# A change to a kernel

A Trainium2 kernel in raw Bass. Each change is traced through the code before it is run; then its result is given, and at the end why.

## The kernel

This version passes the check below. Parts that the changes do not touch are left out, as marked.

~~~python
import concourse.bass as bass
from concourse import mybir
from concourse.alu_op_type import AluOpType as ALU
from contextlib import ExitStack
F32 = mybir.dt.float32
F32R = mybir.dt.float32r
BF16 = mybir.dt.bfloat16
I32 = mybir.dt.int32
U32 = mybir.dt.uint32
ACT = mybir.ActivationFunctionType
AX = mybir.AxisListType
def gnn_and_routed_ffn(nc, x, adj, W1, b1, W3, b3, Wf, bf, gate_w, EW1, EW2, EW3, out):
    P = nc.NUM_PARTITIONS
    N, D = x.shape
    E, _, H = EW1.shape
    KD = D // P
    KH = H // P
    NT = N // P
    CT = 4
    NC = NT // CT
    CW = CT * P
    TOPK = 2
    TILES = (TOPK * N + E * (P - 1)) // P
    EPS = 1e-5
    HW = 512
    RING = 3
    YR = 3
    assert TILES % YR == 0 and NT * E == P and KD == 2
    table = nc.dram_tensor("ffn_in_rows", (N + P, D), F32).ap()
    ctx = ExitStack()
    with ctx:
        def sem(name):
            return ctx.enter_context(nc.semaphore(name))
        KB = 1024
        arena = ctx.enter_context(nc.sbuf_tensor("arena", [P, 202 * KB // 4], F32))
        base = 16512
        def at(name, shape, dtype, kb):
            return nc.alloc_sbuf_tensor_at(name, shape, dtype, offset=base + int(kb * KB))
        adj_s = at("adj_s", [P, NT, N], F32, 0)
        x_in = at("x_in", [P, NT, D], F32, 112)
        Z = at("Z", [P, 2, NT, D], F32R, 128)
        z2 = at("z2", [P, NT, D], F32, 160)
# ... lines 43 to 57 left out
        EWS = 12 * H
# ... lines 59 to 66 left out
        def sb(name, shape, dt):
            return ctx.enter_context(nc.sbuf_tensor(name, shape, dt))
# ... lines 69 to 82 left out
        def cut(*shape):
            n = 1
            for s in shape:
                n *= s
            v = route[:, used[0]:used[0] + n]
            used[0] += n
            if len(shape) == 1:
                return v
            names = " ".join("abcd"[:len(shape)])
            return v.rearrange(f"p ({names}) -> p {names}", **dict(zip("abcd", shape)))
        stats = sb("stats", [P, CT, 6], F32)
        mv = sb("mv", [P, CT, 2], F32)
        std = sb("std", [P, CT], F32)
        rstd = sb("rstd", [P, CT], F32)
        m8 = cut(CT, E)
        ix8 = cut(CT, E).bitcast(U32)
# ... lines 99 to 129 left out
        bank = [ctx.enter_context(nc.psum_tensor(f"bank{i}", [P, HW], F32)) for i in range(8)]
# ... lines 131 to 140 left out
        def token_bank(c, i):
            return (sm + acc[c % 2])[i]
        def oh_slot(c, n):
            m = 2 * CT * c + n
            four = c >= NC - 2
            used = m - 1 if not four or (c == NC - 2 and n < 2) else m - 3
            q, mask, s3 = (oh_q, oh_m, oh_s) if not four or n % 4 < 2 else (oh_q2, oh_m2, oh_s2)
            return q[:, n % 2, :], mask[:, n % 2, :], s3[:, n % 2, :], used
# ... lines 149 to 153 left out
        s_zero = sem("s_zero")
        s_x = [sem(f"s_x_in{g}") for g in range(NC)]
        s_w1 = sem("s_W1_in")
        s_w = sem("s_weights_in")
# ... lines 158 to 162 left out
        s_var = sem("s_var")
        s_xn = sem("s_xn")
        s_xtp = sem("s_xT_psum")
        s_xt = sem("s_xT")
# ... lines 167 to 218 left out
        SLOTS = [NT + (10 if c == NC - 2 else 2) for c in range(NC)]
        HOT = [[NT + k for k in ((10, 10, 11, 11, 12, 12, 13, 13) if c == NC - 2 else (3, 4, 6, 7, 9, 10, 12, 13))]
               for c in range(NC)]
        STEPS = HOT[-1][-1] + 2
        S1 = NC * NT
        block = ctx.enter_context(nc.Block())
        def static(v):
            return isinstance(v, int)
        def expert_load(sp, e, n):
            w = (EW1, EW3, EW2)[n]
            k = (KD, KD, KH)[n]
            one = w[bass.ds(e, 1), :, :].rearrange("o (k p) d -> p (o k) d", k=k)
            sp.dma_start(w_raw[:, n, :].rearrange("p (k d) -> p k d", k=k), one).then_inc(s_raw[n], 16)
        def ew_part(buf, n, lo):
            o = buf * EWS
            if n == 2:
                return ew[:, o + 8 * H + 2 * H * lo:o + 8 * H + 2 * H * (lo + 1)]
            v = ew[:, o + 4 * H * lo:o + 4 * H * (lo + 1)].rearrange("p (k d) -> p k d", k=KD)
            return v[:, :, n * H:(n + 1) * H]
        def raw_part(n):
            raw = w_raw[:, n, :]
            return raw if n == 2 else raw.rearrange("p (k d) -> p k d", k=KD)
        def plan_of(engine, j):
            v = engine.value_load(te_i[0:1, bass.ds(j, 1)], min_val=0, max_val=12 * E * E - 1)
            return v % E, v // E % E, v // (E * E) % 4, v // (4 * E * E)
        def refill(engine, plan, n, third):
            e, _, _, fill = plan
            for buf in range(2):
                with engine.If(fill == buf + 1):
                    third(e + 1, buf, n)
        @block.sync
        def _(sp):
            xv = x.rearrange("(t p) d -> p t d", p=P)
            adj_rows = adj.rearrange("(t p) n -> t p n", p=P)
            def x_load(g):
                sp.dma_start(x_in[:, CT * g:CT * (g + 1), :], xv[:, CT * g:CT * (g + 1), :]).then_inc(s_x[g], 16)
            def weight_load(i, w, done):
                sp.dma_start(Wg[:, i, :, :], w.rearrange("(k p) d -> p k d", p=P)).then_inc(done, 16)
# ... lines 257 to 275 left out
            def residual(c):
                sp.dma_start(x_res[:, :, :], xv[:, CT * c:CT * (c + 1), :]).then_inc(s_xres, 16)
# ... lines 278 to 302 left out
        def _(pool):
            own = [0]
            def settle(ins):
                own[0] += 1
                ins.then_inc(s_pool, 1)
                pool.wait_ge(s_pool, own[0])
            settle(nc.gpsimd.memset(ident[:, :], 0.0))
            nc.gpsimd.affine_select(out=ident[:, :], in_=ident[:, :], compare_op=ALU.not_equal, fill=1.0, base=0,
                                    pattern=[[-1, P]], channel_multiplier=1).then_inc(s_const, 1)
            nc.gpsimd.memset(zero_rows[:, :], 0.0).then_inc(s_const, 1)
            settle(nc.gpsimd.memset(ones_b[:, :], 1.0))
            settle(nc.gpsimd.affine_select(out=tri[:, :], in_=ones_b[:, :], compare_op=ALU.is_gt, fill=0.0, base=0,
                                           pattern=[[1, P]], channel_multiplier=-1))
            nc.gpsimd.iota(iota[:, :], pattern=[[1, P]], base=0, channel_multiplier=0,
                           allow_small_or_imprecise_dtypes=True)
            nc.gpsimd.iota(pcol[:, :], pattern=[[0, 1]], base=0, channel_multiplier=1,
                           allow_small_or_imprecise_dtypes=True)
            nc.gpsimd.iota(vcol[:, :], pattern=[[-P, NT]], base=N, channel_multiplier=-1,
                           allow_small_or_imprecise_dtypes=True).then_inc(s_const, 1)
            settle(nc.gpsimd.memset(m_run[:, :, :], 0.0))
            settle(nc.gpsimd.memset(eq_q[:, :], 1.0))
            settle(nc.gpsimd.affine_select(out=eq_q[:, :], in_=eq_q[:, :], compare_op=ALU.is_ge, fill=0.0, base=0,
                                           pattern=[[-NT, E]], channel_multiplier=1))
            settle(nc.gpsimd.affine_select(out=eq_q[:, :], in_=eq_q[:, :], compare_op=ALU.is_ge, fill=0.0,
                                           base=NT - 1, pattern=[[NT, E]], channel_multiplier=-1)
                   )
            settle(nc.gpsimd.tensor_copy(kq[:, :], pcol[:, :]))
            for e in range(1, E):
                m = nc.gpsimd.tensor_scalar(wt[:, 0:1], pcol[:, :], float(NT * e), float(-NT), ALU.is_ge, ALU.mult)
                settle(m)
                last = nc.gpsimd.tensor_tensor(kq[:, :], kq[:, :], wt[:, 0:1], ALU.add)
                if e < E - 1:
                    settle(last)
            last.then_inc(s_const, 1)
            def split(e, n):
                pool.wait_ge(s_raw[n], 16 * (e + 1))
                nc.gpsimd.tensor_scalar(ew_part(e, n, 0), raw_part(n), 1.0, 0.0, ALU.mult, ALU.add).then_inc(s_whi, 1)
                pool.wait_ge(s_whi, 3 * e + n + 1)
                nc.gpsimd.tensor_tensor(ew_part(e, n, 1), raw_part(n), ew_part(e, n, 0).bitcast(F32),
                                        ALU.subtract).then_inc(s_ew, 1)
            pool.wait_ge(s_lo, S1 + 2 * NT)
            split(0, 0)
            split(0, 1)
            pool.wait_ge(s_lo, S1 + 3 * NT)
            split(0, 2)
            pool.wait_ge(s_lo, 2 * S1)
            for n in range(3):
                split(1, n)
            pool.wait_ge(s_slots, 1)
            pool.wait_ge(s_zero, 32)
            pool.wait_ge(s_xn1st, 16 * NC)
            pool.wait_ge(s_x1st, 16 * NC)
            for j in range(TILES):
                if j >= YR:
                    pool.wait_ge(s_xg[j % YR], 16 * (j // YR))
                nc.gpsimd.indirect_dma_start(
                    out=xg[:, j, :], out_offset=None, in_=table[:, :],
                    in_offset=bass.IndirectOffsetOnAxis(ap=idx[:, j:j + 1], axis=0),
                    bounds_check=N + P - 1).then_inc(s_xg[j % YR], 16)
            def wait_now(which, value):
                pool.wait_ge(which, value)
                pool.sem_inc(s_alone, 1)
            def add_rows(j, u):
                wait_now(s_y, j + 1)
                if not (static(j) and j == 0):
                    wait_now(s_sc, 16 * j)
                nc.gpsimd.indirect_dma_start(
                    out=out[:, :], out_offset=bass.IndirectOffsetOnAxis(ap=idx_st[:, u, :], axis=0),
                    in_=y_st[:, u, :], in_offset=None, bounds_check=N + P - 1,
                    compute_op=ALU.add).then_inc(s_sc, 16)
            for u in range(YR):
                add_rows(u, u)
            pool.wait_ge(s_te, 1)
            with nc.gpsimd.Fori(1, TILES // YR) as i:
                for u in range(YR):
                    j = i * YR + u
                    with nc.gpsimd.If(plan_of(nc.gpsimd, j)[2] == 1):
                        add_rows(j, u)
            for u in range(YR):
                pool.wait_ge(s_xg[u], 16 * (TILES // YR))
            total = nc.gpsimd.value_load(te_i[0:1, TILES + 1:TILES + 2], min_val=E, max_val=TILES)
            pool.wait_ge(s_sc, 16 * total)
        @block.scalar
        def _(act):
            def roots(n):
                act.wait_ge(s_var, n)
                nc.scalar.activation(std[:, :], mv[:, :, 1], ACT.Sqrt).then_inc(s_sqrt, 1)
            def x_T(t):
                act.wait_ge(s_xtp, t + 1)
                if t >= 2:
                    act.wait_ge(s_zp, t - 1)
                nc.scalar.copy(xT[:, t % 2, :, :], x_p[t % 2][:, 0:D].rearrange("p (k n) -> p k n", k=KD)
                               ).then_inc(s_xt, 1)
            def z1_hi(t):
                act.wait_ge(s_zp, t + 1)
                nc.scalar.copy(Z[:, 0, t, :], sm[t % 2][:, 0:D]).then_inc(s_zhi, 1)
            def hi_of_block(s):
                layer, c, jb = s // S1, s % S1 // NT, s % NT
                blk = adj_s[:, CT * c:CT * (c + 1), jb * P:(jb + 1) * P]
                dst = ring[:, s % RING, 0, :].rearrange("p (i n) -> p i n", i=CT)
                if s >= RING:
                    act.wait_ge(s_mm, s - RING + 1)
                if layer == 0:
                    act.wait_ge(s_tp, s + 1)
                    src = tp[s % 2][:, :].rearrange("p (i n) -> p i n", i=CT)
                    nc.scalar.copy(dst, src).then_inc(s_hi, 1)
                    nc.scalar.copy(blk, src).then_inc(s_adjT, 1)
                else:
                    nc.scalar.copy(dst, blk).then_inc(s_hi, 1)
            def hidden(layer, c):
                n = layer * NC + c
                act.wait_ge(s_mm, NT * (n + 1))
                if layer == 0 and c == 0:
                    act.wait_ge(s_zero, 32)
                    act.wait_ge(s_bf, 1)
                if n >= 2:
                    if n - 2 < NC:
                        act.wait_ge(s_z2p, CT * (n - 1))
                    else:
                        act.wait_ge(s_up, CT * (n - 1 - NC))
                for f in range(KD):
                    last = nc.scalar.activation(hT[:, n % 2, f, :], acc[n % 2][f][:, :], ACT.Relu,
                                                bias=bT[:, layer, f:f + 1])
                last.then_inc(s_h, 1)
            def z_hi(t):
                act.wait_ge(s_z2, t + 1)
                act.wait_ge(s_mm, S1 - NT + t + 1)
                nc.scalar.copy(Z[:, 0, t, :], z2[:, t, :]).then_inc(s_zhi, 1)
            def token_work(c, k):
                if k in (3, 4):
                    for i in (2 * k - 6, 2 * k - 5):
                        act.wait_ge(s_up, CT * c + i + 1)
                        if c >= 1:
                            act.wait_ge(s_x1st, 16 * c)
                        nc.scalar.activation(x1[:, i, :], token_bank(c, i)[:, 0:D], ACT.Tanh).then_inc(s_th, 1)
                if k == 7:
                    roots(NC + c + 1)
                if k in (10, 11):
                    for i in (2 * k - 20, 2 * k - 19):
                        act.wait_ge(s_xtp, NT + CT * c + i + 1)
                        nc.scalar.copy(xT[:, i, :, :],
                                       token_bank(c, i)[:, 0:D].rearrange("p (k n) -> p k n", k=KD)).then_inc(s_xt, 1)
                if k == NT:
                    act.wait_ge(s_dlt, c + 1)
                    nc.scalar.activation(ex[:, :], dlt[:, :], ACT.Exp).then_inc(s_exp, 1)
                for n in range(2 * CT):
                    if k == HOT[c][n] + 1:
                        _, mask, s3, _ = oh_slot(c, n)
                        act.wait_ge(s_mask, 2 * CT * c + n + 1)
                        for a in range(2):
                            last = nc.scalar.activation(s3[:, (a + 1) * P:(a + 2) * P], mask, ACT.Copy, scale=whi[:, a, n:n + 1].bitcast(F32))
                        last.then_inc(s_ohw, 1)
            roots(1)
            x_T(0)
            roots(2)
            x_T(1)
            z1_hi(0)
            for s in range(2 * S1):
                layer, c, jb = s // S1, s % S1 // NT, s % NT
                if s == S1:
                    act.wait_ge(s_adjT, S1)
                hi_of_block(s)
                if s == CT:
                    act.wait_ge(s_const, 2)
                    for rows in (table, out):
                        act.dma_start(rows[N:N + P, :], zero_rows[:, :]).then_inc(s_zero, 16)
                if s < NT - 1:
                    if s < NT - 2:
                        x_T(s + 2)
                    z1_hi(s + 1)
                if s in (2, 6):
                    roots(3 + s // 6)
                if jb == 1 and s > NT:
                    n = s // NT - 1
                    hidden(n // NC, n % NC)
                if layer == 0 and c == NC - 1 and 2 <= jb < NT - CT + 2:
                    z_hi(jb - 2)
                if layer == 1 and c == 0 and 5 <= jb < 5 + CT:
                    z_hi(NT - CT + jb - 5)
                if layer == 1 and c >= 2:
                    token_work(c - 2, NT + jb)
                if layer == 1 and c >= 1:
                    token_work(c - 1, jb)
            hidden(1, NC - 1)
            for k in range(NT):
                token_work(NC - 2, NT + k)
                token_work(NC - 1, k)
            for k in range(NT, STEPS):
                token_work(NC - 1, k)
            act.wait_ge(s_exp, NC)
            nc.scalar.activation(dlt[:, :], ex[:, :], ACT.Silu).then_inc(s_alone, 1)
            def xe_hi(j):
                act.wait_ge(s_xep, j + 1)
                if not (static(j) and j == 0):
                    act.wait_ge(s_ab, 2 * j)
                nc.scalar.copy(xeT[:, 0, :, :], xe_p[:, 0:D].rearrange("p (k n) -> p k n", k=KD)).then_inc(s_xehi, 1)
            def y_out(j, u):
                act.wait_ge(s_yp, j + 1)
                if not static(j) or j >= YR:
                    act.wait_ge(s_sc, 16 * (j - YR + 1))
                nc.scalar.copy(idx_st[:, u, :], idx[:, bass.ds(j, 1)])
                nc.scalar.activation(y_st[:, u, :], y_p[:, 0:D], ACT.Copy,
                                     scale=wt[:, bass.ds(j, 1)]).then_inc(s_y, 1)
            def third_hi(e, buf, n):
                act.wait_ge(s_raw[n], 16 * (e + 1))
                nc.scalar.copy(ew_part(buf, n, 0), raw_part(n)).then_inc(s_whi, 1)
            def tile(j, u, plan=None):
                for h in range(2):
                    if plan:
                        refill(nc.scalar, plan, h, third_hi)
                    act.wait_ge(s_ab, 2 * j + h + 1)
                    if not (static(j) and j == 0):
                        act.wait_ge(s_he, 2 * j + h - 1)
                    nc.scalar.activation(sil[:, h, :], up_p[h][:, :], ACT.Silu).then_inc(s_sil, 1)
                if not (static(j) and j == TILES - 1):
                    xe_hi(j + 1)
                if not (static(j) and j == 0):
                    y_out(j - 1, (u - 1) % YR)
                for h in range(2):
                    act.wait_ge(s_hep, 2 * j + h + 1)
                    nc.scalar.copy(heT[:, 0, CT * h:CT * (h + 1), :],
                                   heT_p[h][:, :].rearrange("p (k n) -> p k n", k=CT)).then_inc(s_hehi, 1)
            def guarded(j, u):
                plan = plan_of(nc.scalar, j)
                with nc.scalar.If(plan[2] == 1):
                    tile(j, u, plan)
                with nc.scalar.If(plan[2] == 2):
                    y_out(j - 1, (u - 1) % YR)
                refill(nc.scalar, plan, 2, third_hi)
            xe_hi(0)
            act.wait_ge(s_te, 1)
            tile(0, 0)
            act.wait_ge(s_ew, 6)
            for u in range(1, YR):
                plan = plan_of(nc.scalar, u)
                tile(u, u, plan)
                refill(nc.scalar, plan, 2, third_hi)
            with act.Fori(1, TILES // YR) as i:
                for u in range(YR):
                    guarded(i * YR + u, u)
            with nc.scalar.If(plan_of(nc.scalar, TILES)[2] == 2):
                y_out(TILES - 1, YR - 1)
        @block.vector
        def _(dve):
            own = [0]
            def settle(ins):
                own[0] += 1
                ins.then_inc(s_dve, 1)
                dve.wait_ge(s_dve, own[0])
            def stats_of(src, tiles):
                for i in tiles:
                    last = nc.vector.bn_stats(stats[:, i, :], src(i))
                settle(last)
            def spread():
                for i in range(CT):
                    last = nc.vector.bn_aggr(mv[:, i, :], stats[:, i, :])
                settle(last)
                nc.vector.tensor_scalar(mv[:, :, 1], mv[:, :, 1], EPS, None, ALU.add).then_inc(s_var, 1)
            def roots(n):
                dve.wait_ge(s_sqrt, n)
                settle(nc.vector.reciprocal(rstd[:, :], std[:, :]))
            def x_norm(g):
                dve.wait_ge(s_x[g], 16)
                stats_of(lambda i: x_in[:, CT * g + i, :], range(CT))
                spread()
                roots(g + 1)
                for i in range(CT):
                    v = x_in[:, CT * g + i, :]
                    last = nc.vector.tensor_scalar(v, v, mv[:, i, 0:1], rstd[:, i:i + 1], ALU.subtract, ALU.mult)
                last.then_inc(s_xn, 1)
            def z1_lo(t):
                dve.wait_ge(s_zhi, t + 1)
                nc.vector.tensor_tensor(Z[:, 1, t, :], sm[t % 2][:, 0:D], Z[:, 0, t, :].bitcast(F32),
                                        ALU.subtract).then_inc(s_zlo, 1)
            def lo_of_block(s):
                layer, c, jb = s // S1, s % S1 // NT, s % NT
                if layer == 0:
                    dve.wait_ge(s_adjT, s + 1)
                else:
                    dve.wait_ge(s_hi, s + 1)
                hi = ring[:, s % RING, 0, :].bitcast(F32).rearrange("p (i n) -> p i n", i=CT)
                lo = ring[:, s % RING, 1, :].rearrange("p (i n) -> p i n", i=CT)
                src = adj_s[:, CT * c:CT * (c + 1), jb * P:(jb + 1) * P]
                nc.vector.tensor_tensor(lo, src, hi, ALU.subtract).then_inc(s_lo, 1)
            def z_lo(t):
                dve.wait_ge(s_zhi, NT + t + 1)
                nc.vector.tensor_tensor(Z[:, 1, t, :], z2[:, t, :], Z[:, 0, t, :].bitcast(F32),
                                        ALU.subtract).then_inc(s_zlo, 1)
            def z2_out(t):
                dve.wait_ge(s_z2p, t + 1)
                nc.vector.tensor_copy(z2[:, t, :], sm[t % 2][:, 0:D]).then_inc(s_z2, 1)
            def bc(v, n):
                return v.unsqueeze(len(v.shape)).to_broadcast(list(v.shape) + [n])
            def mark(ins):
                own[0] += 1
                return ins.then_inc(s_dve, 1)
            def marked():
                dve.wait_ge(s_dve, own[0])
            def tile_counts(n):
                tq = tmp_j[:, 0:2 * E].rearrange("p (a e) -> p a e", a=2)
                if n == 0:
                    dve.wait_ge(s_cnt, 1)
                    mark(nc.vector.tensor_scalar(cnt_i[:, :], cnt_p, float(P - 1), None, ALU.add))
                    mark(nc.vector.memset(end[:, :], 1.0))
                if n == 1:
                    marked()
                    mark(nc.vector.tensor_scalar(cnt_i[:, :], cnt_i[:, :], P.bit_length() - 1, None,
                                                 ALU.logical_shift_right))
                if n == 2:
                    marked()
                    settle(nc.vector.tensor_copy(cnt[:, :], cnt_i[:, :]))
                    mark(nc.vector.tensor_scalar(tl[:, 1, :], cnt[:, :], 1.0, None, ALU.max))
                if n == 3:
                    marked()
                    settle(nc.vector.tensor_tensor_scan(cnt[:, :], end[:, :], tl[:, 1, :], 0.0, ALU.mult, ALU.add))
                    mark(nc.vector.tensor_copy(end[:, :], cnt[:, :]))
                if n == 4:
                    marked()
                    settle(nc.vector.tensor_tensor(tl[:, 0, :], end[:, :], tl[:, 1, :], ALU.subtract))
                    for a in range(2):
                        mark(nc.vector.tensor_tensor(tq[:, a, :], tl[:, a, :], eq_q[:, :], ALU.mult))
                if n == 5:
                    marked()
                    mark(nc.vector.tensor_reduce(sq[:, :], tq, AX.X, ALU.add))
                if n == 6:
                    marked()
                    mark(nc.vector.tensor_scalar(sq[:, 0:1], sq[:, 0:1], kq[:, :], 1.0, ALU.add, ALU.add))
                    mark(nc.vector.tensor_tensor(sq[:, 1:2], kq[:, :], sq[:, 1:2], ALU.is_lt))
                if n == 7:
                    marked()
                    settle(nc.vector.tensor_scalar(sq[:, 0:1], sq[:, 0:1], sq[:, 1:2], -1.0, ALU.mult, ALU.add))
                    settle(nc.vector.tensor_scalar(sel[:, 0:TILES], iota[:, 0:TILES], sq[:, 0:1], None,
                                                   ALU.is_equal))
            def one_hot(c, n):
                m = 2 * CT * c + n
                t = CT * c + n % CT
                if n == 0:
                    dve.wait_ge(s_qs, c + 1)
                q, mask, s3, mapped = oh_slot(c, n)
                if c == NC - 2 and n in (2, 3):
                    dve.wait_ge(s_mm, 2 * S1)
                elif mapped > 0:
                    dve.wait_ge(s_inf, mapped)
                nc.vector.tensor_scalar(q, iota[:, :], qf[:, n:n + 1], None, ALU.is_equal)
                nc.vector.tensor_scalar(mask, iota[:, :], sf[:, n:n + 1], None, ALU.is_equal).then_inc(s_mask, 1)
                nc.vector.tensor_scalar(s3[:, 0:P], iota[:, :], sf[:, n:n + 1], vcol[:, t:t + 1],
                                        ALU.is_equal, ALU.mult).then_inc(s_oh, 1)
                if c == NC - 1:
                    tile_counts(n)
            def token_work(c, k):
                for i in {4: (0, 1), 5: (2,), 6: (3,)}.get(k, ()):
                    dve.wait_ge(s_th, CT * c + i + 1)
                    dve.wait_ge(s_xres, 16 * (c + 1))
                    nc.vector.tensor_tensor(x1[:, i, :], x1[:, i, :], x_res[:, i, :], ALU.add).then_inc(s_x1, 1)
                    dve.wait_ge(s_x1, CT * c + i + 1)
                    stats_of(lambda i: x1[:, i, :], [i])
                if k == 6:
                    spread()
                if k == 8:
                    roots(NC + c + 1)
                if k in (8, 9):
                    for i in (2 * k - 16, 2 * k - 15):
                        nc.vector.tensor_scalar(xn1[:, i, :], x1[:, i, :], mv[:, i, 0:1], rstd[:, i:i + 1],
                                                ALU.subtract, ALU.mult).then_inc(s_xn1, 1)
                if k == NT - 2:
                    dve.wait_ge(s_gate, CT * (c + 1))
                    g = gate_p.rearrange("p (i e) -> p i e", e=E)
                    for i in range(CT):
                        last = nc.vector.max(out=m8[:, i, :], in_=g[:, i, :])
                    settle(last)
                    for i in range(CT):
                        last = nc.vector.max_index(out=ix8[:, i, :], in_max=m8[:, i, :], in_values=g[:, i, :])
                    settle(last)
                    nc.vector.tensor_tensor(dlt[:, :], m8[:, :, 1], m8[:, :, 0], ALU.subtract).then_inc(s_dlt, 1)
                    nc.vector.tensor_copy(idxf[:, :, :], ix8[:, :, 0:2].rearrange("p i k -> p k i")).then_inc(s_idxf, 1)
                if k == NT - 1:
                    dve.wait_ge(s_idxf, c + 1)
                    io = iota[:, 0:E].unsqueeze(1).to_broadcast([P, 2 * CT, E])
                    ohv = oh[:, :, :, :].rearrange("p k i e -> p (k i) e")
                    settle(nc.vector.tensor_tensor(ohv, io, bc(idxf.rearrange("p k i -> p (k i)"), E), ALU.is_equal))
                    if c >= 1:
                        settle(nc.vector.tensor_copy(m_run[:, 0, :], m_run[:, CT, :]))
                    mb = m_bf[:, 0, :].rearrange("p (i e) -> p i e", e=E)
                    settle(nc.vector.tensor_tensor(mb, oh[:, 0, :, :], oh[:, 1, :, :], ALU.add))
                    for i in range(CT):
                        settle(nc.vector.tensor_tensor(m_run[:, i + 1, :], m_run[:, i, :], mb[:, i, :], ALU.add))
                    nc.vector.tensor_copy(m_bf[:, 2, 0:E], m_run[:, CT, :])
                    nc.vector.tensor_copy(m_bf[:, 1, :].rearrange("p (i e) -> p i e", e=E),
                                          m_run[:, 0:CT, :]).then_inc(s_m, 1)
                if k == SLOTS[c]:
                    dve.wait_ge(s_pos, c + 1)
                    for k2 in range(2):
                        last = nc.vector.tensor_tensor(ohpos[:, k2, :, :], oh[:, k2, :, :],
                                                       pos_p.rearrange("p (i e) -> p i e", e=E), ALU.mult)
                    settle(last)
                    settle(nc.vector.tensor_reduce(posk[:, :, :], ohpos[:, :, :, :], AX.X, ALU.add))
                    dve.wait_ge(s_exp, c + 1)
                    nc.vector.tensor_scalar(wk[:, 1, :], ex[:, :], 1.0, None, ALU.add)
                    settle(nc.vector.scalar_tensor_tensor(
                        out=gsl[:, :], in0=idxf.rearrange("p k i -> p (k i)"), scalar=float(N),
                        in1=posk.rearrange("p k i -> p (k i)"), op0=ALU.mult, op1=ALU.add))
                    shift = P.bit_length() - 1
                    nc.vector.reciprocal(wk[:, 0, :], wk[:, 1, :])
                    nc.vector.tensor_scalar(qi[:, :], gsl[:, :], shift, None, ALU.logical_shift_right)
                    settle(nc.vector.tensor_scalar(si[:, :], gsl[:, :], P - 1, None, ALU.bitwise_and))
                    nc.vector.tensor_tensor(wk[:, 1, :], ex[:, :], wk[:, 0, :], ALU.mult)
                    nc.vector.tensor_copy(qf[:, :], qi[:, :])
                    settle(nc.vector.tensor_copy(sf[:, :], si[:, :]))
                    wkf = wk.rearrange("p k i -> p (k i)")
                    settle(nc.vector.tensor_copy(whi[:, 0, :], wkf))
                    nc.vector.tensor_tensor(whi[:, 1, :], wkf, whi[:, 0, :].bitcast(F32),
                                            ALU.subtract).then_inc(s_qs, 1)
                for n in range(2 * CT):
                    if k == HOT[c][n]:
                        one_hot(c, n)
            def split_bf():
                dve.wait_ge(s_w, 7 * 16)
                sign = bf_sign[:, :]
                nc.vector.tensor_scalar(one_rows[:, :], iota[0:2, :], 0.0, 1.0, ALU.mult, ALU.add)
                nc.vector.tensor_scalar(sign, pcol[0:2, :], -2.0, 1.0, ALU.mult, ALU.add)
                settle(nc.vector.tensor_copy(bf_hi[:, :], bf_in[:, :]))
                settle(nc.vector.tensor_scalar(bf_hi[:, :], bf_hi[:, :].bitcast(F32), sign, None, ALU.mult))
                nc.vector.scalar_tensor_tensor(out=bf_parts[:, :], in0=bf_in[:, :], scalar=pcol[0:2, :],
                                               in1=bf_hi[:, :].bitcast(F32), op0=ALU.mult, op1=ALU.add).then_inc(s_bf, 1)
            dve.wait_ge(s_const, 3)
            x_norm(0)
            x_norm(1)
            z1_lo(0)
            for s in range(2 * S1):
                layer, c, jb = s // S1, s % S1 // NT, s % NT
                if s == S1:
                    dve.wait_ge(s_adjT, S1)
                lo_of_block(s)
                if s < NT - 1:
                    z1_lo(s + 1)
                if s in (2, 6):
                    x_norm(2 + s // 6)
                if s == NT - 2:
                    dve.wait_ge(s_const, 4)
                    split_bf()
                if layer == 0 and c >= 1 and jb in (3, 4):
                    z2_out(CT * (c - 1) + 2 * jb - 6)
                    z2_out(CT * (c - 1) + 2 * jb - 5)
                if layer == 1 and c == 0 and jb in (3, 4):
                    z2_out(NT - CT + 2 * jb - 6)
                    z2_out(NT - CT + 2 * jb - 5)
                if layer == 0 and c == NC - 1 and 2 <= jb < NT - CT + 2:
                    z_lo(jb - 2)
                if layer == 1 and c == 0 and 5 <= jb < 5 + CT:
                    z_lo(NT - CT + jb - 5)
                if layer == 1 and c >= 2:
                    token_work(c - 2, NT + jb)
                if layer == 1 and c >= 1:
                    token_work(c - 1, jb)
            for k in range(NT):
                token_work(NC - 2, NT + k)
                token_work(NC - 1, k)
            for k in range(NT, STEPS):
                token_work(NC - 1, k)
            dve.wait_ge(s_inf, 2 * NT)
            nc.vector.tensor_copy(info[:, 0, :], info_p[:, 0:P]).then_inc(s_sel, 1)
            settle(nc.vector.tensor_copy(info[:, 1, :], info_p[:, P:2 * P]))
            nc.vector.tensor_tensor(info[:, 1, :], info[:, 1, :], info_p[:, 2 * P:3 * P], ALU.add).then_inc(s_sel, 1)
            dve.wait_ge(s_selp, 1)
            pad = tmp_j[:, 640:640 + TILES]
            settle(nc.vector.tensor_scalar(pad, sel_p, 0.0, pcol[:, :], ALU.is_equal, ALU.mult))
            nc.vector.scalar_tensor_tensor(out=idx[:, :], in0=pad, scalar=float(N), in1=sel_p,
                                           op0=ALU.add, op1=ALU.subtract).then_inc(s_slots, 1)
            dve.wait_ge(s_selp, 2)
            nc.vector.tensor_copy(wt[:, :], wt_p)
            TU = TILES + 1
            cmp = tmp_j[0:1, 16:16 + TU * (E - 1)].rearrange("p (j e) -> p j e", e=E - 1)
            te, use, fill, wk_t = (te_f[:, a, :] for a in range(4))
            ej = end[0:1, 0:E - 1].unsqueeze(1).to_broadcast([1, TU, E - 1])
            settle(nc.vector.tensor_tensor(cmp, ej, bc(iota[0:1, 0:TU], E - 1), ALU.is_le))
            nc.vector.tensor_scalar(use, iota[0:1, 0:TU], end[0:1, E - 1:E], None, ALU.is_lt)
            nc.vector.tensor_scalar(wk_t, iota[0:1, 0:TU], end[0:1, E - 1:E], 2.0, ALU.is_equal, ALU.mult)
            settle(nc.vector.tensor_reduce(te, cmp, AX.X, ALU.add))
            nc.vector.tensor_tensor(use, use, wk_t, ALU.add)
            nc.vector.memset(fill[:, 0:1], 0.0)
            settle(nc.vector.tensor_scalar(te_i[:, 0:TU], te, 1.0, None, ALU.add))
            nc.vector.tensor_tensor(fill[:, 1:TU], te[:, 1:TU], te[:, 0:TU - 1], ALU.subtract)
            nc.vector.tensor_scalar(wk_t, te, float(E - 2), None, ALU.is_le)
            settle(nc.vector.tensor_scalar(te_i[:, 0:TU], te_i[:, 0:TU], 1, None, ALU.bitwise_and))
            settle(nc.vector.tensor_tensor(fill, fill, wk_t, ALU.mult))
            settle(nc.vector.tensor_copy(wk_t, te_i[:, 0:TU]))
            settle(nc.vector.scalar_tensor_tensor(out=fill, in0=wk_t, scalar=1.0, in1=fill,
                                                  op0=ALU.add, op1=ALU.mult))
            settle(nc.vector.scalar_tensor_tensor(out=fill, in0=fill, scalar=4.0, in1=use,
                                                  op0=ALU.mult, op1=ALU.add))
            settle(nc.vector.tensor_scalar(fill, fill, float(E), None, ALU.mult))
            settle(nc.vector.tensor_tensor(fill[:, 1:TU], fill[:, 1:TU], te[:, 0:TU - 1], ALU.add))
            settle(nc.vector.scalar_tensor_tensor(out=te_i[:, 0:TU], in0=fill, scalar=float(E), in1=te,
                                                  op0=ALU.mult, op1=ALU.add))
            nc.vector.tensor_copy(te_i[:, TU:TU + 1], end[0:1, E - 1:E]).then_inc(s_te, 1)
            def row_copy(j, u, i):
                dve.wait_ge(s_xg[u], 16 * (i + 1))
                if not (static(j) and j == 0):
                    dve.wait_ge(s_xep, j)
                nc.vector.tensor_copy(xs[:, :], xg[:, bass.ds(j, 1), :].rearrange("p o d -> p (o d)")).then_inc(s_xs, 1)
            def xe_lo(j):
                dve.wait_ge(s_xehi, j + 1)
                nc.vector.tensor_tensor(xeT[:, 1, :, :], xe_p[:, 0:D].rearrange("p (k n) -> p k n", k=KD),
                                        xeT[:, 0, :, :].bitcast(F32), ALU.subtract).then_inc(s_xelo, 1)
            def third_lo(e, buf, n):
                dve.wait_ge(s_whi, 3 * e + n + 1)
                nc.vector.tensor_tensor(ew_part(buf, n, 1), raw_part(n), ew_part(buf, n, 0).bitcast(F32),
                                        ALU.subtract).then_inc(s_ew, 1)
            def tile(j, u, i, plan=None):
                if not (static(j) and j == TILES - 1):
                    row_copy(j + 1, (u + 1) % YR, i + (u + 1) // YR)
                if plan:
                    refill(nc.vector, plan, 0, third_lo)
                for h in range(2):
                    dve.wait_ge(s_sil, 2 * j + h + 1)
                    if not (static(j) and j == 0):
                        dve.wait_ge(s_hep, 2 * j)
                    nc.vector.tensor_tensor(he[:, h * HW:(h + 1) * HW], sil[:, h, :], up_p[2 + h][:, :],
                                            ALU.mult).then_inc(s_he, 1)
                if plan:
                    refill(nc.vector, plan, 1, third_lo)
                if not (static(j) and j == TILES - 1):
                    xe_lo(j + 1)
                for h in range(2):
                    dve.wait_ge(s_hehi, 2 * j + h + 1)
                    nc.vector.tensor_tensor(heT[:, 1, CT * h:CT * (h + 1), :],
                                            heT_p[h][:, :].rearrange("p (k n) -> p k n", k=CT),
                                            heT[:, 0, CT * h:CT * (h + 1), :].bitcast(F32),
                                            ALU.subtract).then_inc(s_helo, 1)
            def guarded(j, u, i):
                plan = plan_of(nc.vector, j)
                with nc.vector.If(plan[2] == 1):
                    tile(j, u, i, plan)
                refill(nc.vector, plan, 2, third_lo)
            dve.wait_ge(s_te, 1)
            row_copy(0, 0, 0)
            xe_lo(0)
            tile(0, 0, 0)
            dve.wait_ge(s_ew, 6)
            for u in range(1, YR):
                plan = plan_of(nc.vector, u)
                tile(u, u, 0, plan)
                refill(nc.vector, plan, 2, third_lo)
            with dve.Fori(1, TILES // YR - 1) as i:
                for u in range(YR):
                    guarded(i * YR + u, u, i)
            for u in range(YR):
                guarded(TILES - YR + u, u, TILES // YR - 1)
        @block.tensor
        def _(pe):
            pe.wait_ge(s_const, 3)
            pe.wait_ge(s_w1, 16)
            def x_T(t):
                pe.wait_ge(s_xn, t // CT + 1)
                if t >= 2:
                    pe.wait_ge(s_xt, t - 1)
                for k in range(KD):
                    last = nc.tensor.transpose(x_p[t % 2][:, k * P:(k + 1) * P], x_in[:, t, k * P:(k + 1) * P],
                                               ident[:, :])
                last.then_inc(s_xtp, 1)
            def z1_rows(t):
                pe.wait_ge(s_xt, t + 1)
                if t >= 2:
                    pe.wait_ge(s_zlo, t - 1)
                for k in range(KD):
                    last = nc.tensor.matmul(sm[t % 2][:, 0:D], xT[:, t % 2, k, :], Wg[:, 0, k, :],
                                            start=(k == 0), stop=(k == KD - 1))
                last.then_inc(s_zp, 1)
            def transpose_block(s):
                c, jb = s // NT, s % NT
                if jb == 0:
                    for par in range(2):
                        pe.wait_ge(s_adj[par], 16 * (CT * (c + 1) // 2))
                if s >= 2:
                    pe.wait_ge(s_adjT, s - 1)
                for i in range(CT):
                    last = nc.tensor.transpose(tp[s % 2][:, i * P:(i + 1) * P],
                                               adj_s[:, CT * c + i, jb * P:(jb + 1) * P], ident[:, :])
                last.then_inc(s_tp, 1)
            def product(s):
                n, jb = s // NT, s % NT
                pe.wait_ge(s_lo, s + 1)
                if n == 0:
                    pe.wait_ge(s_zlo, jb + 1)
                if n == NC:
                    pe.wait_ge(s_zlo, NT + jb + 1)
                if jb == 0 and n >= 2:
# ... lines 890 to 901 left out
            def z2_rows(t):
                c = t // CT
                pe.wait_ge(s_h, c + 1)
                if t >= 2:
                    pe.wait_ge(s_z2, t - 1)
                for k in range(KD):
                    last = nc.tensor.matmul(sm[t % 2][:, 0:D], hT[:, c % 2, k, (t % CT) * P:(t % CT + 1) * P],
                                            Wg[:, 1, k, :], start=(k == 0), stop=(k == KD - 1))
                last.then_inc(s_z2p, 1)
            def slot_map(c, n):
                m = 2 * CT * c + n
                pe.wait_ge(s_oh, m + 1)
                pe.wait_ge(s_ohw, m + 1)
                q, _, s3, _ = oh_slot(c, n)
                nc.tensor.matmul(info_p[:, 0:3 * P], q, s3, start=(m == 0),
                                 stop=(m == 2 * NT - 1)).then_inc(s_inf, 1)
# ... lines 918 to 986 left out
            def rows_T(j):
                pe.wait_ge(s_xs, j + 1)
                if not (static(j) and j == 0):
                    pe.wait_ge(s_xelo, j)
                for k in range(KD):
                    last = nc.tensor.transpose(xe_p[:, k * P:(k + 1) * P], xs[:, k * P:(k + 1) * P], ident[:, :])
                last.then_inc(s_xep, 1)
            def three(out_ap, k0, k1, stat, w_at):
                for k in range(k0, k1):
                    for sl, wl in ((0, 0), (0, 1), (1, 0)):
                        last = nc.tensor.matmul(out_ap, stat[:, sl, k, :], w_at(k, wl),
                                                start=(k == k0 and sl == wl == 0), stop=(k == k1 - 1 and sl == 1))
                return last
            def up_from(j, buf):
                for h in range(2):
                    if not (static(j) and j == 0):
                        pe.wait_ge(s_he, 2 * j - 1 + h)
                    for m in range(2):
                        o = buf * EWS + m * H + h * HW
                        last = three(up_p[2 * m + h][:, :], 0, KD, xeT,
                                     lambda k, lo: ew[:, o + 4 * H * lo + 2 * H * k:][:, 0:HW])
                    last.then_inc(s_ab, 1)
            def down_from(buf):
                o = buf * EWS + 8 * H
                three(y_p[:, 0:D], 0, KH, heT, lambda k, lo: ew[:, o + 2 * H * lo + D * k:][:, 0:D]).then_inc(s_yp, 1)
            def up(j, e):
                pe.wait_ge(s_ew, 3 * e + 2)
                pe.wait_ge(s_xelo, j + 1)
                side = e % 2
                for buf in range(2):
                    with nc.tensor.If(side == buf):
                        up_from(j, buf)
            def down(j, e):
                pe.wait_ge(s_ew, 3 * e + 3)
                pe.wait_ge(s_helo, 2 * j + 2)
                if not (static(j) and j == 0):
                    pe.wait_ge(s_y, j)
                if static(e):
                    down_from(e % 2)
                    return
                side = e % 2
                for buf in range(2):
                    with nc.tensor.If(side == buf):
                        down_from(buf)
            def hidden_T(j):
                for h in range(2):
                    pe.wait_ge(s_he, 2 * j + h + 1)
                    for k in range(CT):
                        last = nc.tensor.transpose(heT_p[h][:, k * P:(k + 1) * P],
                                                   he[:, (CT * h + k) * P:(CT * h + k + 1) * P], ident[:, :])
                    last.then_inc(s_hep, 1)
            def outputs_before(j, plan):
                with nc.tensor.If(plan[2] > 0):
                    down(j - 1, plan[1])
            def middle(j, plan, last=False):
                outputs_before(j, plan)
                following = plan_of(nc.tensor, j + 1)
                with nc.tensor.If(plan[2] == 1):
                    hidden_T(j)
                with nc.tensor.If(following[2] == 1):
                    up(j + 1, following[0])
                    if last:
                        pe.wait_ge(s_xelo, TILES)
                    else:
                        rows_T(j + 2)
                return following
# ... lines 1053 to 1072 left out
_INS = ['x', 'adj', 'L0_gnn_W1', 'L0_gnn_b1', 'L0_gnn_W3', 'L0_gnn_b3', 'L0_gnn_Wf', 'L0_gnn_bf', 'L0_ffn_gate_w',
        'L0_ffn_W1', 'L0_ffn_W2', 'L0_ffn_W3']
def kernel(**inputs):
# ... lines 1076 to 1080 left out
    for name in _INS:
        a = np.ascontiguousarray(inputs[name])
        arrays[f"in_{name}"] = a
        args.append(nc.dram_tensor(f"in_{name}", a.shape, mybir.dt.from_np(a.dtype), kind="ExternalInput").ap())
    n, d = inputs['x'].shape
    o = nc.dram_tensor("out_0", (n + nc.NUM_PARTITIONS, d), F32, kind="ExternalOutput").ap()
# ... lines 1087 to 1090 left out
~~~

## The check

Each version is built for the chip and then run in the instruction-level simulator with its race detector on. The run must end, and the outputs must be finite and agree with the reference within bounds. A version can fail by a data race, a semaphore race, a deadlock, NaN or inf, wrong values, a read of memory that it has not written, or a refusal by the build. The simulator fills memory that was never written with NaN and refuses most reads of bytes that still belong to an earlier tile.

## Change 1, to the kernel above

~~~diff
--- before.py
+++ after.py
@@ -454,7 +454,6 @@
                         last.then_inc(s_ohw, 1)
             roots(1)
             x_T(0)
-            roots(2)
             x_T(1)
             z1_hi(0)
             for s in range(2 * S1):
@@ -462,6 +461,8 @@
                 if s == S1:
                     act.wait_ge(s_adjT, S1)
                 hi_of_block(s)
+                if s < NT - CT and s % CT == 2:
+                    roots(2 + s // CT)
                 if s == CT:
                     act.wait_ge(s_const, 2)
                     for rows in (table, out):
@@ -470,8 +471,6 @@
                     if s < NT - 2:
                         x_T(s + 2)
                     z1_hi(s + 1)
-                if s in (2, 6):
-                    roots(3 + s // 6)
                 if jb == 1 and s > NT:
                     n = s // NT - 1
                     hidden(n // NC, n % NC)
@@ -561,15 +560,19 @@
             def roots(n):
                 dve.wait_ge(s_sqrt, n)
                 settle(nc.vector.reciprocal(rstd[:, :], std[:, :]))
-            def x_norm(g):
-                dve.wait_ge(s_x[g], 16)
-                stats_of(lambda i: x_in[:, CT * g + i, :], range(CT))
-                spread()
-                roots(g + 1)
-                for i in range(CT):
-                    v = x_in[:, CT * g + i, :]
-                    last = nc.vector.tensor_scalar(v, v, mv[:, i, 0:1], rstd[:, i:i + 1], ALU.subtract, ALU.mult)
-                last.then_inc(s_xn, 1)
+            def x_norm(g, part):
+                if part < 2:
+                    dve.wait_ge(s_x[g], 16)
+                    stats_of(lambda i: x_in[:, CT * g + i, :], (2 * part, 2 * part + 1))
+                if part == 1:
+                    spread()
+                if part == 2:
+                    roots(g + 1)
+                    for i in range(CT):
+                        v = x_in[:, CT * g + i, :]
+                        last = nc.vector.tensor_scalar(v, v, mv[:, i, 0:1], rstd[:, i:i + 1],
+                                                       ALU.subtract, ALU.mult)
+                    last.then_inc(s_xn, 1)
             def z1_lo(t):
                 dve.wait_ge(s_zhi, t + 1)
                 nc.vector.tensor_tensor(Z[:, 1, t, :], sm[t % 2][:, 0:D], Z[:, 0, t, :].bitcast(F32),
@@ -725,18 +728,18 @@
                 nc.vector.scalar_tensor_tensor(out=bf_parts[:, :], in0=bf_in[:, :], scalar=pcol[0:2, :],
                                                in1=bf_hi[:, :].bitcast(F32), op0=ALU.mult, op1=ALU.add).then_inc(s_bf, 1)
             dve.wait_ge(s_const, 3)
-            x_norm(0)
-            x_norm(1)
+            for part in range(3):
+                x_norm(0, part)
             z1_lo(0)
             for s in range(2 * S1):
                 layer, c, jb = s // S1, s % S1 // NT, s % NT
                 if s == S1:
                     dve.wait_ge(s_adjT, S1)
                 lo_of_block(s)
+                if s < NT - CT and s % CT < 3:
+                    x_norm(1 + s // CT, s % CT)
                 if s < NT - 1:
                     z1_lo(s + 1)
-                if s in (2, 6):
-                    x_norm(2 + s // 6)
                 if s == NT - 2:
                     dve.wait_ge(s_const, 4)
                     split_bf()
~~~

### Trace

1. Hunks in order.
 - ACT prologue: `roots(2)` goes.
 - ACT loop: `if s < NT - CT and s % CT == 2: roots(2 + s // CT)` arrives after `hi_of_block(s)`, ahead of `x_T(s + 2)`.
 - ACT loop: `if s in (2, 6): roots(3 + s // 6)` goes.
 - DVE `x_norm(g, part)`: part 0 takes statistics of tiles 0 and 1 of the group, part 1 those of tiles 2 and 3 plus `spread()`, part 2 `roots(g + 1)` and the normalisation. It touches `stats`, `mv`, `std`, `rstd`, `x_in`, `s_x`, `s_var`, `s_sqrt`, `s_xn`, `s_dve`.
 - DVE prologue: only group 0 is normalised there.
 - DVE loop: `x_norm(1 + s // CT, s % CT)` for s < 12 and s % 4 < 3, between `lo_of_block(s)` and `z1_lo(s + 1)`; the old call after `z1_lo` goes.

2. Constants. `E` is used with `NT * E == P`; the modular code is consistent with E = 8 and NT = 16, and the printed `NC = NT // CT` then gives NC = 4 and S1 = 64. The loop places group 1 at s = 0, 1, 2, group 2 at s = 4, 5, 6, group 3 at s = 8, 9, 10. ACT roots: s = 2 gives 2, s = 6 gives 3, s = 10 gives 4. Every group is normalised once, and `s_var`, `s_sqrt`, `s_xn` each reach 4 as before. The later `roots(NC + c + 1)` therefore still starts at 5 on both engines.

3. Does the prologue still close? DVE runs parts 0, 1, 2 of group 0: `s_var` = 1, waits `s_sqrt` 1 from ACT `roots(1)`, then `s_xn` = 1. ACT `x_T(0)` and `x_T(1)` need PE transposes of tiles 0 and 1, and PE asks `pe.wait_ge(s_xn, t // CT + 1)`, which is 1 for both. `z1_hi(0)` needs `z1_rows(0)`, which needs `s_xt` 1. `z1_lo(0)` then gets `s_zhi` 1. The removed `roots(2)` waited for `s_var` 2, which now comes only in the loop; both halves moved together.

4. First trips, ACT against DVE.
 - s = 0: ACT does `hi_of_block(0)`, `x_T(2)`, `z1_hi(1)`. DVE does `lo_of_block(0)` on `s_adjT` 1, part 0 of group 1 on `s_x[1]` 16, then `z1_lo(1)` on `s_zhi` 2.
 - s = 1: ACT `hi_of_block(1)`, `x_T(3)` (tile 3, group 0), `z1_hi(2)`. DVE `lo_of_block(1)`, part 1 giving `s_var` 2, `z1_lo(2)` on `s_zhi` 3.
 - s = 2: ACT `hi_of_block(2)` gives `s_adjT` 3, then `roots(2)` finds `s_var` 2 coming from DVE's trip 1, which needs nothing from ACT beyond trip 1. DVE `lo_of_block(2)`, then part 2 waits `s_sqrt` 2, normalises, `s_xn` = 2, then `z1_lo(3)`.
 - ACT next runs `x_T(4)`, whose transpose needs `s_xn` 2. DVE increments it before it blocks in `z1_lo(3)` on `s_zhi` 4. Had part 2 stood after `z1_lo(3)`, there would be a cycle; the new position avoids it.

5. Middle and last trips. At s = 6 ACT does `hi_of_block(6)`, `roots(3)`, `x_T(8)`; DVE part 1 at s = 5 gave `s_var` 3, part 2 at s = 6 gives `s_xn` 3, which tile 8 needs. At s = 10: `roots(4)`, `x_T(12)`, `s_xn` 4. Tile 15 is taken at s = 13. So every group's `s_xn` arrives on the very trip on which ACT first needs it, with no trip of slack.

6. Can PE be holding tile 4g before something the DVE's part 2 needs? Part 2 at s = 6 follows `lo_of_block(6)`, which needs `s_adjT` 7 from ACT `hi_of_block(6)`, which needs `s_tp` 7 (`transpose_block(6)`) and `s_mm` 4 (`product(3)`). If PE waited in `x_T(8)` before issuing `transpose_block(6)`, that would be a cycle. `x_T(8)` itself waits `s_xt` 7, from ACT trip 4. The order of calls in PE's main loop is left out, so this cannot be settled from a printed line. ACT consumes block s before tile s + 2, and the double buffers `tp[s % 2]` let PE run a block ahead: `transpose_block(6)` waits only for `s_adjT` 5, also ACT trip 4, and an order matching the consumer puts it first. `product(3)` needs `s_lo` 4 and `s_zlo` 4, both from DVE trips 2 and 3. The printed lines show no cycle; this remains the open risk.

7. Is `mv` or `stats` overwritten early? Part 0 of group 2 at s = 4 writes `stats[:, 0:2]`; `bn_aggr` of group 1 read them at s = 1 and was settled. `spread()` of group 2 writes `mv` at s = 5; of the readers, ACT's Sqrt is closed by `dve.wait_ge(s_sqrt, n)` at s = 2, and group 1's normalisation, earlier on the DVE, by the settled `stats_of` of group 2 at s = 4 and s = 5, whose waits cover the DVE's earlier operations. Nothing else writes `stats`, `mv`, `std` or `rstd` during layer 0: `token_work` starts in layer 1.

8. Same-engine reads after writes. The Trainium skill's Vector engine page warns that the DRAIN does not make a same-engine read-after-write safe without a semaphore. `stats_of` settles its last instruction in each part, so all four `bn_stats` are covered before `bn_aggr`; in-order completion covers the first of each pair. `bn_aggr` is settled before the EPS addition. `rstd` is settled in `roots`. The normalisation's `mv[:, i, 0:1]` is column 0, untouched by the unsettled EPS addition, and that addition finished before ACT's Sqrt was released.

9. `std`: ACT's `roots(3)` overwrites it only after `s_var` 3, which DVE raises after the settled reciprocal of group 1. `rstd` of group 2 is written at s = 6, after group 1's normalisation, which the settled operations of group 2's parts 0 and 1 at s = 4 and s = 5 cover. `settle` counts in one `own[0]` shared with later `mark`, in program order, so its waits stay exact.

10. `x_in`: part 2 has no `s_x` wait, but parts 0 and 1 waited earlier on the same engine. PE reads a group only after `s_xn`, raised by the last of four in-order writes. Waiting later for `s_x[1]` to `s_x[3]` holds back no load through a reused slice, since loads go into distinct slices of `x_in`; whether it can starve depends on the order of SP's loads, which is left out.

11. Operands: every slice and opcode is one that the old code already formed; the tuple `(2 * part, 2 * part + 1)` gives indices 0 to 3. No new allocation.

12. Weighing. No data race or unwritten read follows from the changed lines. The riskiest access is PE's transpose of tile 4 right after its in-loop normalisation, closed by `pe.wait_ge(s_xn, t // CT + 1)`. The remaining doubt is a deadlock through PE's unseen order, which the ACT order makes unlikely. The version is expected to pass.

Verdict before the run: it passes the check (chance of passing: 82 in 100).

### Result

The version passed the check.

## Why change 1 passed

A near version deadlocked:

~~~text
DeadlockException: Deadlock detected!
simulate(): machine quiescent with 17 timeline(s) still parked — deadlock:
  core 0 I-124: parked on SemWait { wait: SyncWait { sync_type: semaphore, id: 118, ant_name: Some("s_z_psum"), wait_mode: sem_ge_imm, wait_value: Some(16), wait_reg: None }, receive_overhead_ns: 0 }
  core 0 I-2074: parked on SemWait { wait: SyncWait { sync_type: semaphore, id: 119, ant_name: Some("s_z_hi"), wait_mode: sem_ge_imm, wait_value: Some(4), wait_reg: None }, receive_overhead_ns: 7 }
[cut]
~~~

From that version to this one:

~~~diff
--- before.py
+++ after.py
@@ -737,8 +737,8 @@
                     dve.wait_ge(s_adjT, S1)
                 lo_of_block(s)
+                if s < NT - CT and s % CT < 3:
+                    x_norm(1 + s // CT, s % CT)
                 if s < NT - 1:
                     z1_lo(s + 1)
-                if s // CT < NC - 1 and s % CT != CT - 1 and s < NT:
-                    x_norm(1 + s // CT, s % CT)
                 if s == NT - 2:
                     dve.wait_ge(s_const, 4)
~~~

`x_norm` part 2 for a group must stand ahead of the same trip's `z1_lo` in the DVE's program. At s = 2 in this version, the DVE runs `lo_of_block(2)`, then part 2 of group 1, which raises `s_xn` to 2, and only then `z1_lo(3)`, which waits for `s_zhi` 4. ACT in the same trip runs `hi_of_block(2)`, `roots(2)`, `x_T(4)`, `z1_hi(3)`. `x_T(4)` needs `s_xtp` 5, and PE's transpose of tile 4 needs `pe.wait_ge(s_xn, t // CT + 1)`, which is 2.

The near version puts the `x_norm` call after `z1_lo(s + 1)`. Then `z1_lo(3)` waits for `z1_hi(3)`, which stands behind `x_T(4)`, which waits for PE, which waits for part 2, which stands behind `z1_lo(3)`. The message shows a wait on `s_z_hi` for 4, which fits `z1_lo(3)`. The wait on `s_z_psum` for 16 is likely a bystander waiting for all of z1; the cut message does not name its engine.

The rule comes from the code: each engine runs its own program in order, so a producer must not stand behind a wait that depends on it. In the kernel before the change `x_norm(1)` ran before the loop, and `x_norm(2)` at s = 2, ahead of tile 8 at s = 6.

On a chip. No chip run of this version is shown, and a pass in the simulator leaves that open.

The trace in hindsight. The forecast was right. Step 4 decided it: it predicted that part 2 after `z1_lo(3)` makes a cycle, and the near version's wait for `s_z_hi` 4 is that one. Its semaphore values recount correctly, as do those of steps 5 and 6. 

Step 2 inferred E = 8, NT = 16 from unprinted shapes. Step 6 rested on PE's left-out main loop and guessed that `transpose_block(6)` precedes the transpose of tile 8; step 10 left open SP's load order. The pass settles both, as far as the simulator goes: neither order deadlocks.

To carry over. When work is moved from a prologue into an engine's loop, check that on the trip where another engine first needs its result, it stands ahead of any wait on that engine's later output, here `x_norm` part 2 ahead of `z1_lo`.
